# A change to a kernel

A Trainium2 kernel in Tile for eight cores. Each change is traced through the code before it is run; then its result is given, and at the end why.

## The inputs

From the reference program:

~~~python
kernel_name = 'mk_conv_preact_d2_conv_nhwc32_4b165c'
def setup_float32(seed: int = 0):
    np.random.seed(seed)
    _w = jnp.asarray
    def _rec_inputs():
        import jax
        import jax.numpy as jnp
        _gk = jax.random.key(0)
        x = -0.0002928 + 1 * jax.random.normal(jax.random.fold_in(_gk, 1), (16, 256, 32, 32), jnp.float32)
        return x
    x = _rec_inputs()
    def _L0_conv_setup():
        import jax, jax.numpy as jnp
        import numpy as np
        B, C, W, H = (16, 256, 32, 32)
        HEADS = 4
        key = jax.random.key(0)
        ks = jax.random.split(key, 9)
        d = C // HEADS
        return {'x': jax.random.normal(ks[0], (B, C, W, H), jnp.float32), 'Wq': jax.random.normal(ks[1], (C, C), jnp.float32) * 0.05, 'bq': jax.random.normal(ks[2], (C,), jnp.float32) * 0.05, 'Wk': jax.random.normal(ks[3], (C, C), jnp.float32) * 0.05, 'bk': jax.random.normal(ks[4], (C,), jnp.float32) * 0.05, 'Wv': jax.random.normal(ks[5], (C, C), jnp.float32) * 0.05, 'bv': jax.random.normal(ks[6], (C,), jnp.float32) * 0.05, 'rel_h': jax.random.normal(ks[7], (1, HEADS, d, 1, H), jnp.float32), 'rel_w': jax.random.normal(ks[8], (1, HEADS, d, W, 1), jnp.float32)}
    _L0_conv_all = _L0_conv_setup()
    _L0_conv_in = {k: v for k, v in _L0_conv_all.items() if k in ('Wq', 'bq', 'Wk', 'bk', 'Wv', 'bv', 'rel_h', 'rel_w', )}
    del _L0_conv_all
    def _L1_conv_setup():
        import jax, jax.numpy as jnp
        import numpy as np
        B, C, W, H = (16, 256, 32, 32)
        HEADS = 4
        key = jax.random.key(0)
        ks = jax.random.split(key, 9)
        d = C // HEADS
        return {'x': jax.random.normal(ks[0], (B, C, W, H), jnp.float32), 'Wq': jax.random.normal(ks[1], (C, C), jnp.float32) * 0.05, 'bq': jax.random.normal(ks[2], (C,), jnp.float32) * 0.05, 'Wk': jax.random.normal(ks[3], (C, C), jnp.float32) * 0.05, 'bk': jax.random.normal(ks[4], (C,), jnp.float32) * 0.05, 'Wv': jax.random.normal(ks[5], (C, C), jnp.float32) * 0.05, 'bv': jax.random.normal(ks[6], (C,), jnp.float32) * 0.05, 'rel_h': jax.random.normal(ks[7], (1, HEADS, d, 1, H), jnp.float32), 'rel_w': jax.random.normal(ks[8], (1, HEADS, d, W, 1), jnp.float32)}
    _L1_conv_all = _L1_conv_setup()
    _L1_conv_in = {k: v for k, v in _L1_conv_all.items() if k in ('Wq', 'bq', 'Wk', 'bk', 'Wv', 'bv', 'rel_h', 'rel_w', )}
    del _L1_conv_all
    return {
        "x": x,
        "L0_conv_Wq": _L0_conv_in["Wq"],
        "L0_conv_bq": _L0_conv_in["bq"],
        "L0_conv_Wk": _L0_conv_in["Wk"],
        "L0_conv_bk": _L0_conv_in["bk"],
        "L0_conv_Wv": _L0_conv_in["Wv"],
        "L0_conv_bv": _L0_conv_in["bv"],
        "L0_conv_rel_h": _L0_conv_in["rel_h"],
        "L0_conv_rel_w": _L0_conv_in["rel_w"],
        "L1_conv_Wq": _L1_conv_in["Wq"],
        "L1_conv_bq": _L1_conv_in["bq"],
        "L1_conv_Wk": _L1_conv_in["Wk"],
        "L1_conv_bk": _L1_conv_in["bk"],
        "L1_conv_Wv": _L1_conv_in["Wv"],
        "L1_conv_bv": _L1_conv_in["bv"],
        "L1_conv_rel_h": _L1_conv_in["rel_h"],
        "L1_conv_rel_w": _L1_conv_in["rel_w"],
    }
def setup_inputs():
    return {k: jnp.asarray(v).astype(jnp.bfloat16) for k, v in setup_float32(0).items()}
~~~

## The kernel

This version passes the check below.

~~~python
import concourse.bass as bass
import concourse.tile as tile
from concourse import mybir
from concourse.libnrt import PhysicalAddress, get_dma_mask_from_physical, logical_to_physical_core_id
BF = mybir.dt.bfloat16
F32 = mybir.dt.float32
I32 = mybir.dt.int32
ALU = mybir.AluOpType
AF = mybir.ActivationFunctionType
AX = mybir.AxisListType
ET = mybir.EngineType
NB = 2
HEADS, D = 4, 64
N = 1024
CT = 2
GROUPS = 16
N_ARMS = 256
EPS = 1e-5
RECIP_LO, RECIP_HI = 1e-34, 1e25
WV_NORM = 100.0
CHECKS = 16 * 8 + 4
LNAMES = ("L0_conv_", "L1_conv_")
def input_shard_spec():
    return {"x": (("core_a", "core_b", "hbm"), None, None, None)}
class Net:
    def __init__(self, tc, ins, outs, fast, tag):
        self.tc, self.nc, self.ins, self.outs = tc, tc.nc, ins, outs
        self.fast, self.tag = fast, tag
        self.xh, self.vt, self.x1, self.zt, self.pt, self.ot, self.av = {}, {}, {}, {}, {}, {}, {}
        self.outt, self.ab, self.sq = {}, {}, {}
    def pools(self, stack):
        tc, t = self.tc, self.tag
        e = stack.enter_context
        self.const = e(tc.tile_pool(name=t + "const", bufs=1))
        self.work = e(tc.tile_pool(name=t + "work", bufs=2))
        PS = bass.MemoryType.PSUM
        self.ps_s = e(tc.tile_pool(name=t + "pss", bufs=2, space=PS))
        self.ps_av = e(tc.tile_pool(name=t + "psav", bufs=2, space=PS))
        self.ps_m = e(tc.tile_pool(name=t + "psm", bufs=2, space=PS))
    def load(self):
        nc, ins, cp = self.nc, self.ins, self.const
        self.x = [cp.tile([128, CT, N], BF, name=f"x{b}") for b in range(NB)]
        xin = ins["x"].rearrange("b (k p) w h -> b p k (w h)", p=128)
        nc.sync.dma_start(out=self.x[0][:, 0, :], in_=xin[0, :, 0, :])
        nc.scalar.dma_start(out=self.x[0][:, 1, :], in_=xin[0, :, 1, :])
        nc.scalar.preload_act_table_set("natural_log_exp_and_others")
        self.wn = {(l, w): cp.tile([128, CT, 256], BF, name=f"wn{l}{w}") for l in range(2) for w in "qkv"}
        self.bqk16 = cp.tile([128, 2, HEADS], BF, name="bqk16")
        self.bv16 = cp.tile([128, 2, CT], BF, name="bv16")
        self.b0 = cp.tile([64, 2, D], BF, name="b0")
        self.rh = cp.tile([64, 2, HEADS, 32], BF, name="rh")
        self.rw = cp.tile([64, 2, HEADS, 32], BF, name="rw")
        def weight(l, w, q):
            q.dma_start(out=self.wn[l, w][:], in_=ins[LNAMES[l] + "W" + w].rearrange("(k p) c -> p k c", p=128))
        def rels(l, q):
            q.dma_start(out=self.rh[:, l], in_=ins[LNAMES[l] + "rel_h"].rearrange("a e d b h -> d (a e) (b h)"))
            q.dma_start(out=self.rw[:, l], in_=ins[LNAMES[l] + "rel_w"].rearrange("a e d w b -> d (a e) (w b)"))
        def biases(l, q):
            L = LNAMES[l]
            with nc.allow_non_contiguous_dma(reason="bias columns"):
                q.dma_start(out=self.bqk16[0:64, l], in_=ins[L + "bq"].rearrange("(e d) -> d e", d=D))
                q.dma_start(out=self.bqk16[64:128, l], in_=ins[L + "bk"].rearrange("(e d) -> d e", d=D))
                q.dma_start(out=self.bv16[:, l], in_=ins[L + "bv"].rearrange("(k p) -> p k", p=128))
        weight(0, "q", nc.sync)
        weight(0, "k", nc.sync)
        rels(0, nc.sync)
        for i, w in enumerate("qk"):
            nc.sync.dma_start(out=self.b0[:, i], in_=ins[LNAMES[0] + "b" + w][0:D].unsqueeze(0).to_broadcast([64, D]))
        weight(0, "v", nc.sync)
        nc.sync.dma_start(out=self.x[1][:], in_=xin[1])
        for l in range(2):
            biases(l, nc.sync)
        rels(1, nc.sync)
        for w in "qkv":
            weight(1, w, nc.sync)
        self.ident = cp.tile([128, 128], BF, name="ident")
        self.ones = cp.tile([128, 128], F32, name="ones")
        self.ones16 = cp.tile([128, 64], BF, name="ones16")
        self.eps = cp.tile([128, 1], F32, name="eps")
        self.zero = cp.tile([128, GROUPS], F32, name="zero")
        nc.vector.memset(self.ident[:], 0.0)
        nc.gpsimd.affine_select(out=self.ident[:], in_=self.ident[:], compare_op=ALU.not_equal, fill=1.0,
                                base=0, pattern=[[-1, 128]], channel_multiplier=1)
        nc.vector.memset(self.ones16[:], 1.0)
        nc.vector.memset(self.ones[:], 1.0)
        nc.vector.memset(self.eps[:], EPS)
        nc.vector.memset(self.zero[:], 0.0)
        self.bqk = cp.tile([128, 2, HEADS], F32, name="bqk")
        self.bv = cp.tile([128, 2, CT], F32, name="bv")
        self.R = cp.tile([128, CHECKS], F32, name="recips")
        self.busy = cp.tile([128, 512], BF, name="busy")
        nc.gpsimd.memset(self.busy[:], 0.0)
        self.wz = [cp.tile([128, CT, HEADS, 128], BF, name=f"wz{l}") for l in range(2)]
        self.wv = [cp.tile([128, CT, 256], BF, name=f"wv{l}") for l in range(2)]
        self.y = [[cp.tile([128, 32, 32], BF, name=f"y{l}{h}") for h in range(HEADS)] for l in range(2)]
        self.st = {}
    def bias_casts(self):
        nc = self.nc
        for l in range(2):
            nc.gpsimd.tensor_copy(self.bqk[:, l], self.bqk16[:, l])
            nc.gpsimd.tensor_copy(self.bv[:, l], self.bv16[:, l])
    def first_head(self):
        nc, cp, wk, x = self.nc, self.const, self.work, self.x[0]
        self.onehot = cp.tile([64, 32], BF, name="onehot")
        oneg = cp.tile([128, GROUPS], F32, name="oneg")
        gmean = cp.tile([128, 4, GROUPS, 2], F32, name="gmean")
        eye32 = cp.tile([32, 32], F32, name="eye32")
        with nc.allow_low_precision("one-hot"):
            nc.vector.tensor_reduce(self.onehot[:], self.ident[0:64].rearrange("p (a h) -> p h a", a=4), axis=AX.X,
                                    op=ALU.add)
        nc.vector.tensor_reduce(oneg[:], self.ident[:].rearrange("p (a g t) -> p g a t", a=4, t=2), axis=AX.XY,
                                op=ALU.add)
        nc.vector.tensor_scalar(gmean[:], oneg[:].unsqueeze(1).unsqueeze(3).to_broadcast([128, 4, GROUPS, 2]),
                                1.0 / (2 * 32 * 256), None, op0=ALU.mult)
        nc.vector.tensor_copy(eye32[:], self.ident[0:32, 0:32])
        wps = self.ps_m.tile([128, 512], F32, name="warm", tag="m")
        def warm(n):
            for _ in range(n):
                nc.tensor.matmul(wps[:], self.busy[:, 0:128], self.busy[:], start=True, stop=True)
        sums = [self.ps_av.tile([128, 1], F32, name=f"tsum{i}", tag="av") for i in range(2)]
        s = wk.tile([128, 2], F32, name="tsums", tag="tsums")
        def add_up(i, src, k, lo, hi):
            for c in range(lo, hi):
                nc.tensor.matmul(sums[i][:], src[:, c * 128:(c + 1) * 128], self.ones16[:, 0:1],
                                 start=k == 0 and c == 0, stop=k == CT - 1 and c == 7)
        sq = [wk.tile([128, N], BF, name=f"sqb{k}", tag=f"sqb{k}", bufs=1) for k in range(CT)]
        for hf in range(2):
            c = slice(hf * 512, hf * 512 + 512)
            nc.scalar.activation(sq[0][:, c], x[:, 0, c], AF.Square)
            nc.vector.tensor_tensor(sq[1][:, c], x[:, 1, c], x[:, 1, c], op=ALU.mult)
        warm(5)
        for k in range(CT):
            add_up(0, x[:, k], k, 0, 8)
            warm(2)
        nc.vector.tensor_copy(s[:, 0:1], sums[0][:])
        for k in range(CT):
            add_up(1, sq[k], k, 0, 8)
        nc.vector.tensor_copy(s[:, 1:2], sums[1][:])
        cps = self.ps_s.tile([128, 2], F32, name="cps", tag="s")
        warm(1)
        self.wtrans(0, "q", "s", (0,))
        self.wtrans(0, "k", "s", (0,))
        nc.tensor.matmul(cps[:], gmean[:].rearrange("p a g t -> p (a g t)"), s[:], start=True, stop=True)
        wsp = self.ps_av.tile([64, 128], F32, name="wsp", tag="av")
        for k in range(CT):
            nc.tensor.matmul(wsp[:], self.ones16[:], self.wz[0][:, k, 0, :], start=k == 0, stop=k == CT - 1)
        zps = self.ps_s.tile([128, N], F32, name="zps0", tag="s")
        for hf in range(2):
            c = slice(hf * 512, hf * 512 + 512)
            for k in range(CT):
                nc.tensor.matmul(zps[:, c], self.wz[0][:, k, 0, :], x[:, k, c], start=k == 0, stop=False)
        co = wk.tile([128, 8], F32, name="co", tag="co")
        nc.scalar.activation(co[:, 1:2], cps[:, 0:1], AF.Square)
        nc.vector.tensor_copy(co[:, 0:1], cps[:, 0:1])
        nc.vector.scalar_tensor_tensor(co[:, 2:3], cps[:, 1:2], co[:, 1:2], self.zero[:, 0:1], op0=ALU.subtract,
                                       op1=ALU.max)
        wsb = wk.tile([64, 128], F32, name="wsb", tag="wsb")
        nc.vector.tensor_scalar(wsb[:], wsp[:], co[0:64, 0:1], None, op0=ALU.mult)
        nc.scalar.activation(co[:, 3:4], co[:, 2:3], AF.Ln, bias=self.eps[:])
        nc.scalar.activation(co[:, 4:5], co[:, 3:4], AF.Exp, scale=0.5)
        nc.scalar.activation(co[:, 5:6], co[:, 3:4], AF.Exp, scale=-0.5)
        fold = wk.tile([64, 128], BF, name="fold", tag="fold")
        nc.vector.scalar_tensor_tensor(wsb[:], self.b0[:].rearrange("p a d -> p (a d)"), co[0:64, 4:5], wsb[:],
                                       op0=ALU.mult, op1=ALU.subtract)
        nc.vector.tensor_copy(fold[:], wsb[:])
        nc.vector.tensor_tensor(fold[32:64], wsb[32:64], fold[32:64], op=ALU.subtract)
        diag = wk.tile([32, 2, 32], F32, name="diag", tag="diag")
        nc.scalar.activation(diag[:, 0], eye32[:], AF.Copy, scale=co[0:32, 5:6])
        rps = self.ps_m.tile([128, 2, 32], F32, name="rps", tag="m")
        nc.tensor.matmul(rps[:, 0], self.ones[0:32], diag[:, 0], start=True, stop=True)
        ab = cp.tile([128, 2, 32], F32, name="ab0")
        nc.scalar.copy(ab[:, 0], rps[:, 0])
        self.zt[0] = wk.tile([128, N], BF, name="z", tag="z", bufs=3)
        z = self.zt[0]
        yf = self.y[0][0][64:128].rearrange("p w h -> p (w h)")
        for hf in range(2):
            c = slice(hf * 512, hf * 512 + 512)
            nc.tensor.matmul(zps[:, c], fold[:], self.onehot[:].unsqueeze(1).to_broadcast([64, 16, 32]), start=False,
                             stop=True)
            v3 = "p (w h) -> p w h"
            nc.vector.tensor_tensor(z[:, c].rearrange(v3, h=32), zps[:, c].rearrange(v3, h=32),
                                    ab[:, 0].unsqueeze(1).to_broadcast([128, 16, 32]), op=ALU.mult)
            (nc.scalar.copy if hf == 0 else nc.vector.tensor_copy)(yf[:, c], z[0:64, c])
        nc.vector.scalar_tensor_tensor(co[:, 6:7], co[:, 0:1], -1.0, co[:, 5:6], op0=ALU.mult, op1=ALU.mult)
        nc.vector.tensor_scalar(diag[:, 1], eye32[:], co[0:32, 6:7], None, op0=ALU.mult)
        nc.tensor.matmul(rps[:, 1], self.ones[0:32], diag[:, 1], start=True, stop=True)
        nc.vector.tensor_copy(ab[:, 1], rps[:, 1])
        self.ab[0] = [ab[:, i].unsqueeze(1) for i in range(2)]
    def rel(self, l, h):
        shp = [64, 32, 32]
        self.nc.gpsimd.tensor_tensor(
            self.y[l][h][0:64], self.rh[:, l, h, :].unsqueeze(1).to_broadcast(shp),
            self.rw[:, l, h, :].unsqueeze(2).to_broadcast(shp), op=ALU.add)
    def wtrans(self, l, w, eng, kos=(0, 1)):
        nc = self.nc
        cp = nc.vector.tensor_copy if eng == "v" else nc.scalar.copy
        for ko in kos:
            ps = self.ps_m.tile([128, CT, 128], BF, name="wps", tag="m")
            for kc in range(CT):
                nc.tensor.transpose(ps[:, kc, :], self.wn[l, w][:, ko, kc * 128:(kc + 1) * 128], self.ident[:])
            if w == "v":
                cp(self.wv[l][:, :, ko * 128:(ko + 1) * 128], ps[:])
            else:
                o = 0 if w == "q" else 64
                cp(self.wz[l][:, :, 2 * ko:2 * ko + 2, o:o + 64], ps[:].rearrange("c k (e d) -> c k e d", d=D))
    def gn_src(self, b, l):
        return self.x[b] if l == 0 else self.x1[b]
    def gn_square(self, b, l, k):
        x = self.gn_src(b, l)[:, k, :]
        sq = self.sq[b, k] = self.work.tile([128, N], F32, name="sq", tag="sq")
        self.nc.gpsimd.tensor_tensor(sq[:], x, x, op=ALU.mult)
    def gn_sums(self, b, l, k):
        nc, wk = self.nc, self.work
        x = self.gn_src(b, l)[:, k, :]
        if k == 0:
            self.st[b] = wk.tile([128, CT, 2, GROUPS], F32, name="st", tag="st")
        nc.vector.tensor_reduce(self.st[b][:, k, 0], x.rearrange("p (w g t) -> p g w t", g=GROUPS, t=2), axis=AX.XY,
                                op=ALU.add)
    def gn_squares(self, b, k):
        self.nc.vector.tensor_reduce(self.st[b][:, k, 1],
                                     self.sq[b, k][:].rearrange("p (w g t) -> p g w t", g=GROUPS, t=2), axis=AX.XY,
                                     op=ALU.add)
    def gn_coef(self, b):
        nc, wk, st = self.nc, self.work, self.st[b]
        ps = self.ps_m.tile([128, 2, GROUPS], F32, name="gnps", tag="m")
        for k in range(CT):
            nc.tensor.matmul(ps[:], self.ones[:], st[:, k], start=k == 0, stop=k == CT - 1)
        m = wk.tile([128, 2, GROUPS], F32, name="gm", tag="gm")
        v = wk.tile([128, GROUPS], F32, name="gv", tag="gv")
        ab = wk.tile([128, 2, GROUPS], F32, name="gab", tag="gab")
        nc.vector.tensor_scalar(m[:], ps[:], 1.0 / (2 * 32 * 256), None, op0=ALU.mult)
        nc.vector.tensor_tensor(v[:], m[:, 0], m[:, 0], op=ALU.mult)
        nc.vector.tensor_tensor(v[:], m[:, 1], v[:], op=ALU.subtract)
        nc.vector.tensor_tensor(v[:], v[:], self.zero[:], op=ALU.max)
        self.gn = m, v, ab
    def gn_coef2(self, b):
        nc = self.nc
        m, v, ab = self.gn
        nc.scalar.activation(v[:], v[:], AF.Ln, bias=self.eps[:])
        nc.scalar.activation(ab[:, 0], v[:], AF.Exp, scale=-0.5)
        nc.gpsimd.tensor_tensor(ab[:, 1], m[:, 0], ab[:, 0], op=ALU.mult)
        nc.gpsimd.tensor_tensor(ab[:, 1], self.zero[:], ab[:, 1], op=ALU.subtract)
        self.ab[b] = [ab[:, i].unsqueeze(1).unsqueeze(3) for i in range(2)]
    def gn_apply(self, b, l, hf):
        nc, wk = self.nc, self.work
        x = self.gn_src(b, l)
        if hf == 0:
            self.xh[b] = wk.tile([128, CT, N], BF, name="xh", tag="xh", bufs=2)
        xh = self.xh[b]
        a, o = self.ab[b]
        if len(a.shape) == 4:
            view, shp = (lambda t: t.rearrange("p (w g t) -> p w g t", g=GROUPS, t=2)), [128, 16, GROUPS, 2]
        else:
            view, shp = (lambda t: t.rearrange("p (w h) -> p w h", h=32)), [128, 16, 32]
        c = slice(hf * 512, hf * 512 + 512)
        for k in range(CT):
            tmp = wk.tile([128, 512], F32, name="gtmp", tag=f"gtmp{k}", bufs=2)
            e1 = nc.vector if k == 0 else nc.gpsimd
            e1.tensor_tensor(view(tmp[:]), view(x[:, k, c]), a.to_broadcast(shp), op=ALU.mult)
            e1.tensor_tensor(view(xh[:, k, c]), view(tmp[:]), o.to_broadcast(shp), op=ALU.add)
    def projz(self, t, half):
        nc = self.nc
        b, l, h = self.unit(t)
        if half == 0:
            self.zt[t] = self.work.tile([128, N], BF, name="z", tag="z", bufs=3)
        z = self.zt[t]
        ps = self.ps_m.tile([128, 512], F32, name="zps", tag="m")
        cols = slice(half * 512, half * 512 + 512)
        for k in range(CT):
            nc.tensor.matmul(ps[:], self.wz[l][:, k, h, :], self.xh[b][:, k, cols], start=k == 0, stop=k == CT - 1)
        nc.vector.tensor_scalar(z[:, cols], ps[:], self.bqk[:, l, h:h + 1], None, op0=ALU.add)
        yf = self.y[l][h][64:128].rearrange("p w h -> p (w h)")
        nc.vector.tensor_copy(yf[:, cols], z[0:64, cols])
    def projv(self, b, l, jp):
        nc = self.nc
        if jp == 0:
            v = self.work.tile([128, 8, HEADS, D + 1], BF, name="vt", tag="vt", bufs=2)
            nc.gpsimd.memset(v[:, :, :, D:D + 1], 1.0)
            self.vt[b] = v
        ps = self.ps_m.tile([128, 2, HEADS, D], F32, name="vps", tag="m")
        for i in range(2):
            j = 2 * jp + i
            for k in range(CT):
                nc.tensor.matmul(ps[:, i].rearrange("p e d -> p (e d)"), self.xh[b][:, k, j * 128:(j + 1) * 128],
                                 self.wv[l][:, k, :], start=k == 0, stop=k == CT - 1)
        nc.vector.tensor_copy(self.vt[b][:, 2 * jp:2 * jp + 2, :, 0:D], ps[:])
    def unit(self, t):
        b, l = ((0, 0), (1, 0), (0, 1), (1, 1))[t // 4]
        return b, l, t % 4
    def score(self, t, j):
        nc = self.nc
        b, l, h = self.unit(t)
        if j == 0:
            self.pt[t] = self.work.tile([128, 8, N], BF, name="pt", tag="pt", bufs=3)
        ps = self.ps_s.tile([128, N], F32, name="sps", tag="s")
        yf = self.y[l][h][:].rearrange("p w h -> p (w h)")
        split = t == 15 and j == 7
        for i in range(2):
            c = slice(i * 512, i * 512 + 512)
            nc.tensor.matmul(ps[:, c], self.zt[t][:, j * 128:(j + 1) * 128], yf[:, c], start=True, stop=True)
        step = 512 if split else N
        for c in range(0, N, step):
            nc.scalar.activation(self.pt[t][:, j, c:c + step], ps[:, c:c + step], AF.Exp)
    def score_safe(self, t, m):
        nc, wk = self.nc, self.work
        b, l, h = self.unit(t)
        if m == 0:
            self.pt[t] = wk.tile([128, 8, N], BF, name="pt", tag="pt", bufs=3)
        ps = self.ps_s.tile([128, N], F32, name="sps", tag="s")
        yf = self.y[l][h][:].rearrange("p w h -> p (w h)")
        for i in range(2):
            nc.tensor.matmul(ps[:, i * 512:(i + 1) * 512], yf[:, m * 128:(m + 1) * 128],
                             self.zt[t][:, i * 512:(i + 1) * 512], start=True, stop=True)
        mx = wk.tile([128, 1], F32, name="mx", tag="mx")
        nc.vector.tensor_reduce(mx[:], ps[:], axis=AX.X, op=ALU.max)
        nc.vector.tensor_scalar(mx[:], mx[:], -1.0, None, op0=ALU.mult)
        pr = wk.tile([128, N], BF, name="pr", tag="pr")
        nc.scalar.activation(pr[:], ps[:], AF.Exp, bias=mx[:])
        for q in range(2):
            tp = self.ps_m.tile([128, 4, 128], BF, name="ptp", tag="m")
            for i in range(4):
                j = 4 * q + i
                nc.tensor.transpose(tp[:, i, :], pr[:, j * 128:(j + 1) * 128], self.ident[:])
            nc.vector.tensor_copy(self.pt[t][:, 4 * q:4 * q + 4, m * 128:(m + 1) * 128], tp[:])
    def attnv(self, t, m):
        nc = self.nc
        b, l, h = self.unit(t)
        if m % 4 == 0:
            self.av[t] = self.ps_av.tile([128, 4, D + 1], F32, name="av", tag="av")
        av = self.av[t]
        for j in range(8):
            nc.tensor.matmul(av[:, m % 4, :], self.pt[t][:, j, m * 128:(m + 1) * 128], self.vt[b][:, j, h, :],
                             start=j == 0, stop=j == 7)
        if m % 4 == 3:
            self.normalize(t, m // 4, av)
    def attnv_last(self, t, half, j):
        nc = self.nc
        b, l, h = self.unit(t)
        if j == 0:
            self.av[t, half] = self.ps_av.tile([128, 4, D + 1], F32, name="av", tag="av")
        av = self.av[t, half]
        for i in range(4):
            m = 4 * half + i
            nc.tensor.matmul(av[:, i, :], self.pt[t][:, j, m * 128:(m + 1) * 128], self.vt[b][:, j, h, :],
                             start=j == 0 and i == 0, stop=j == 7, skip_group_check=True)
        if j == 7:
            self.normalize(t, half, av)
    def normalize(self, t, half, av):
        nc = self.nc
        if t % 2 == 0 and half == 0:
            self.ot[t // 2] = self.work.tile([128, 8, 128], BF, name="o", tag="o", bufs=3)
        o = self.ot[t // 2]
        m0 = 4 * half
        r = self.R[:, t * 8 + m0:t * 8 + m0 + 4]
        nc.vector.reciprocal(r, av[:, :, D])
        c0 = (t % 2) * D
        nc.vector.tensor_tensor(o[:, m0:m0 + 4, c0:c0 + D], av[:, :, 0:D], r.unsqueeze(2).to_broadcast([128, 4, D]),
                                op=ALU.mult)
    def finish(self, t, half, rows=slice(0, 128)):
        nc = self.nc
        b, l, h = self.unit(t)
        k = h // 2
        ps = self.ps_m.tile([128, 512], BF, name="fps", tag="m")
        for i in range(4):
            nc.tensor.transpose(ps[0:rows.stop, i * 128:(i + 1) * 128], self.ot[t // 2][:, half * 4 + i, 0:rows.stop],
                                self.ident[:])
        cols = slice(half * 512, half * 512 + 512)
        if l == 0:
            if k == 0 and half == 0:
                self.x1[b] = self.work.tile([128, CT, N], F32, name="x1", tag="x1", bufs=2)
            base, o = self.x[b], self.x1[b][:, k, cols]
        else:
            if half == 0 and rows.start == 0:
                self.outt[b, k] = self.work.tile([128, N], BF, name="outt", tag="outt", bufs=4)
            base, o = self.x1[b], self.outt[b, k][rows, cols]
        nc.vector.scalar_tensor_tensor(o, ps[rows], self.bv[rows, l, k:k + 1], base[rows, k, cols], op0=ALU.add,
                                       op1=ALU.add)
    def value_norms(self):
        nc = self.nc
        for l in range(2):
            r = self.R[:, 128 + 2 * l:130 + 2 * l]
            nc.vector.tensor_reduce(r, self.wn[l, "v"][:], axis=AX.X, op=ALU.add, apply_absolute_value=True)
            nc.vector.tensor_scalar(r, r, RECIP_HI / WV_NORM, 1.0, op0=ALU.mult, op1=ALU.add)
    def count_good(self, i, lo, hi):
        nc, wk = self.nc, self.work
        if i == 0:
            self.good = wk.tile([128, 2], F32, name="good", tag="good")
        g = wk.tile([128, hi - lo], F32, name="inwin", tag=f"inwin{i}")
        nc.vector.tensor_scalar(g[:], self.R[:, lo:hi], RECIP_LO, None, op0=ALU.is_ge)
        nc.vector.scalar_tensor_tensor(g[:], self.R[:, lo:hi], RECIP_HI, g[:], op0=ALU.is_le, op1=ALU.mult)
        nc.vector.tensor_reduce(self.good[:, i:i + 1], g[:], axis=AX.X, op=ALU.add)
FULL = slice(0, 128)
def schedule(net, ship, done):
    fill = {}
    def at(t, j, f):
        fill.setdefault((t, j), []).append(f)
    for t in range(13):
        for m in range(8):
            at(*((t + 1, m + 2) if m < 6 else (t + 2, m - 6)), lambda t=t, m=m: net.attnv(t, m))
    for m, j in enumerate((2, 3, 4, 5, 6, 6, 7, 7)):
        at(14, j, lambda m=m: net.attnv(13, m))
    for m, j in enumerate((2, 2, 3, 3, 4, 4, 5, 5)):
        at(15, j, lambda m=m: net.attnv(14, m))
    for half, j, slot in ((0, 0, 4), (0, 1, 4), (0, 2, 5), (0, 3, 5), (1, 0, 6), (1, 1, 6), (0, 4, 6), (1, 2, 6), (1, 3, 7),
                          (0, 5, 7), (1, 4, 7), (1, 5, 8), (0, 6, 8), (1, 6, 8)):
        at(15, slot, lambda half=half, j=j: net.attnv_last(15, half, j))
    for k in range(CT):
        at(1, 1 + 4 * k, lambda k=k: net.gn_sums(1, 0, k))
        at(1, 3 + 4 * k, lambda k=k: net.gn_squares(1, k))
    at(0, 4, lambda: net.gn_square(1, 0, 1))
    at(2, 1, lambda: net.gn_coef(1))
    at(2, 2, lambda: net.gn_coef2(1))
    for hf in range(2):
        at(0, 0, lambda hf=hf: net.gn_apply(0, 0, hf))
        at(2, 4 + 2 * hf, lambda hf=hf: net.gn_apply(1, 0, hf))
    for h in range(HEADS):
        at(3, 2 * h, lambda h=h: net.rel(1, h))
    for h in range(2, HEADS):
        at(0, 2 * h, lambda h=h: net.rel(0, h))
    at(0, 2, lambda: net.wtrans(0, "v", "v"))
    for w in "qk":
        at(0, 7, lambda w=w: net.wtrans(0, w, "v", (1,)))
    for i, w in enumerate("qkv"):
        at(3, 5 + i, lambda w=w: net.wtrans(1, w, "v"))
    for t in range(16):
        b, l, h = net.unit(t)
        if h == 0:
            for jp in range(4):
                at(t, (3 if t == 0 else 1) + jp, lambda b=b, l=l, jp=jp: net.projv(b, l, jp))
        if t + 1 < 16:
            for hf in range(2):
                at(t, (6 if t == 0 else 3) + hf, lambda t=t, hf=hf: net.projz(t + 1, hf))
        if t % 2 == 1 and t < 12:
            k = h // 2
            at(t + 2, 2, lambda t=t: net.finish(t, 0))
            at(t + 2, 3, lambda t=t: net.finish(t, 1))
            if l == 1:
                at(t + 2, 3, lambda b=b, k=k: ship(net, b, k, FULL, slice(0, N)))
            else:
                at(t + 2, 4, lambda b=b, k=k: net.gn_square(b, 1, k))
                at(t + 2, 4, lambda b=b, k=k: net.gn_sums(b, 1, k))
                at(t + 2, 7, lambda b=b, k=k: net.gn_squares(b, k))
                if h == 3:
                    at(t + 3, 1, lambda b=b: net.gn_coef(b))
                    at(t + 3, 2, lambda b=b: net.gn_coef2(b))
                    for hf in range(2):
                        at(t + 3, 4 + 2 * hf, lambda b=b, hf=hf: net.gn_apply(b, 1, hf))
    def send_head(t):
        rows = slice(64 * (t % 2), 64 * (t % 2) + 64)
        for hf in range(2):
            net.finish(t, hf, rows)
        ship(net, 1, (t - 12) // 2, rows, slice(0, N))
    at(14, 2, lambda: send_head(12))
    at(15, 0, lambda: send_head(13))
    at(15, 6, lambda: send_head(14))
    at(2, 7, net.value_norms)
    at(15, 1, lambda: net.count_good(0, 0, 104))
    net.load()
    with net.tc.manual_schedule(engines={ET.PE, ET.Activation, ET.DVE, ET.Pool}):
        net.rel(0, 0)
        net.rel(0, 1)
        net.gn_square(1, 0, 0)
        net.first_head()
        net.bias_casts()
        for t in range(16):
            for j in range(9):
                if j < 8:
                    net.score(t, j)
                for f in fill.get((t, j), []):
                    f()
        for half in range(2):
            net.attnv_last(15, half, 7)
        for half in range(2):
            net.finish(15, half, slice(64, 128))
            ship(net, 1, 1, slice(64, 128), slice(half * 512, half * 512 + 512))
        net.count_good(1, 104, CHECKS)
        done(net)
def schedule_safe(net, ship):
    net.load()
    net.bias_casts()
    for l in range(2):
        for w in "qkv":
            net.wtrans(l, w, "v")
        for h in range(HEADS):
            net.rel(l, h)
    for t in range(16):
        b, l, h = net.unit(t)
        if h == 0:
            for k in range(CT):
                net.gn_square(b, l, k)
                net.gn_sums(b, l, k)
                net.gn_squares(b, k)
            net.gn_coef(b)
            net.gn_coef2(b)
            for hf in range(2):
                net.gn_apply(b, l, hf)
            for jp in range(4):
                net.projv(b, l, jp)
        for hf in range(2):
            net.projz(t, hf)
        for m in range(8):
            net.score_safe(t, m)
        for m in range(8):
            net.attnv(t, m)
        if t % 2 == 1:
            for hf in range(2):
                net.finish(t, hf)
            if l == 1:
                ship(net, b, h // 2)
def kernel_body(tc, ins, outs):
    from contextlib import ExitStack
    nc = tc.nc
    out = outs[0]
    dram = nc.dram_tensor("recv", [2, 8, 128, N], BF)
    groups = [list(range(8))]
    outv = out.rearrange("(r b) (k p) w h -> r b k p (w h)", b=NB, p=128)
    def arms(engines):
        for arm in tc.SwitchCoreId(engines, n=N_ARMS):
            rank = arm.logical % 8
            node = arm.node_id_4 & 1
            dst = logical_to_physical_core_id(arm.logical - rank, node, trn_type="TRN2")
            yield arm, rank, dst
    def fast(bad):
        with ExitStack() as stack:
            keep = stack.enter_context(tc.tile_pool(name="keep", bufs=1))
            late = [keep.tile([128, 8, N], BF, name=f"late{k}") for k in range(CT)]
            flag = keep.tile([1, 8], F32, name="flag")
            flags = keep.tile([1, 8, 8], F32, name="flags")
            cc = stack.enter_context(tc.collective(replica_groups=groups, sems=8,
                                                   shared_outs=[dram[:], late[0][:], late[1][:], flags[:]]))
            net = Net(tc, ins, outs, True, "f")
            net.pools(stack)
            nc.gpsimd.memset(flag[:], 0.0)
            count = [0]
            def ship(net, b, k, rows, cols):
                i = count[0]
                count[0] += 1
                sem = cc.sems[i]
                src = net.outt[b, k][rows, cols]
                def land(r):
                    return dram[i, r] if i < 2 else late[k][rows, r, cols]
                (nc.sync if i < 5 else nc.scalar).dma_start(out=outv[0, b, k, rows, cols], in_=src)
                for arm, rank, dst in arms([ET.Pool]):
                    pa = PhysicalAddress.from_phys(dst)
                    if rank:
                        cc.remote_dma(land(rank), src, remote_sem=sem, pid=pa.pnc, routing_id=arm.pa.rid,
                                      dma_engine_mask=get_dma_mask_from_physical(arm.pa.phys, dst))
                    else:
                        got = [land(r) for r in range(1, 8)]
                        if i == 0:
                            cc.wait_entry_barrier(synchronizes=got)
                        cc.wait_inc(sem, 3 * 16 + 4 * 8, acquire=got)
                for arm, rank, dst in arms([ET.SP]):
                    if rank == 0:
                        if i < 2:
                            nc.sync.dma_start(out=outv[1:8, b, k], in_=dram[i, 1:8])
                        else:
                            nc.sync.dma_start(out=outv[1:8, b, k, rows, cols].rearrange("r p n -> p r n"),
                                              in_=late[k][rows, 1:8, cols])
            def done(net):
                ps = net.ps_m.tile([1, 1], F32, name="cnt", tag="m")
                for i in range(2):
                    nc.tensor.matmul(ps[:], net.good[:, i:i + 1], net.ones[:, 0:1], start=i == 0, stop=i == 1)
                nc.vector.tensor_copy(flag[:, 0:1], ps[:])
                cc.remote_dma_broadcast_einops(flags[:], flag[:], remote_sem=cc.sems[7], repeat="R p f -> S p R f")
                cc.wait_inc(cc.sems[7], 16, acquire=[flags[:]])
                tot = net.work.tile([1, 1], F32, name="tot", tag="tot")
                nc.vector.tensor_reduce(tot[:], flags[:, :, 0], axis=AX.X, op=ALU.add)
                nc.vector.tensor_scalar(bad[:], tot[:], -1.0, float(8 * 128 * CHECKS), op0=ALU.mult, op1=ALU.add)
            schedule(net, ship, done)
    def safe():
        with ExitStack() as stack:
            net = Net(tc, ins, outs, False, "g")
            net.pools(stack)
            cc = stack.enter_context(tc.collective(replica_groups=groups, shared_outs=[], sems=4))
            raise NotImplementedError
    with tc.tile_pool(name="verdict", bufs=1) as vp:
        bad = vp.tile([1, 1], I32, name="bad")
        fast(bad)
def kernel(tc, ins, outs):
    kernel_body(tc, ins, outs)
~~~

## The check

Each version is built for the chip and then run in the instruction-level simulator with its race detector on. The run must end, and the outputs must be finite and agree with the reference within bounds. A version can fail by a data race, a semaphore race, a deadlock, NaN or inf, wrong values, a read of memory that it has not written, or a refusal by the build. The simulator fills memory that was never written with NaN and refuses most reads of bytes that still belong to an earlier tile. Tile gives a tile its slot at its first write; tiles of one tag take their slots in the order in which the code first writes them, while other ready work may be reordered; a deadlock over slots is found when the kernel is built.

## Change 1, to the kernel above

~~~diff
--- before.py
+++ after.py
@@ -258,32 +258,42 @@
             e1 = nc.vector if k == 0 else nc.gpsimd
             e1.tensor_tensor(view(tmp[:]), view(x[:, k, c]), a.to_broadcast(shp), op=ALU.mult)
             e1.tensor_tensor(view(xh[:, k, c]), view(tmp[:]), o.to_broadcast(shp), op=ALU.add)
-    def projz(self, t, half):
+    def projz(self, t, width=512):
         nc = self.nc
         b, l, h = self.unit(t)
-        if half == 0:
-            self.zt[t] = self.work.tile([128, N], BF, name="z", tag="z", bufs=3)
-        z = self.zt[t]
-        ps = self.ps_m.tile([128, 512], F32, name="zps", tag="m")
-        cols = slice(half * 512, half * 512 + 512)
-        for k in range(CT):
-            nc.tensor.matmul(ps[:], self.wz[l][:, k, h, :], self.xh[b][:, k, cols], start=k == 0, stop=k == CT - 1)
-        nc.vector.tensor_scalar(z[:, cols], ps[:], self.bqk[:, l, h:h + 1], None, op0=ALU.add)
-        yf = self.y[l][h][64:128].rearrange("p w h -> p (w h)")
-        nc.vector.tensor_copy(yf[:, cols], z[0:64, cols])
-    def projv(self, b, l, jp):
-        nc = self.nc
-        if jp == 0:
-            v = self.work.tile([128, 8, HEADS, D + 1], BF, name="vt", tag="vt", bufs=2)
-            nc.gpsimd.memset(v[:, :, :, D:D + 1], 1.0)
-            self.vt[b] = v
-        ps = self.ps_m.tile([128, 2, HEADS, D], F32, name="vps", tag="m")
-        for i in range(2):
-            j = 2 * jp + i
+        tiles = {}
+        def step(half, c, k):
+            if c == 0 and k == 0:
+                if half == 0:
+                    self.zt[t] = self.work.tile([128, N], BF, name="z", tag="z", bufs=3)
+                tiles[half] = self.ps_m.tile([128, 512], F32, name="zps", tag="m")
+            z, ps = self.zt[t], tiles[half]
+            nc.tensor.matmul(ps[:, c:c + width], self.wz[l][:, k, h, :],
+                             self.xh[b][:, k, half * 512 + c:half * 512 + c + width], start=k == 0, stop=k == CT - 1)
+            if c + width == 512 and k == CT - 1:
+                cols = slice(half * 512, half * 512 + 512)
+                nc.vector.tensor_scalar(z[:, cols], ps[:], self.bqk[:, l, h:h + 1], None, op0=ALU.add)
+                yf = self.y[l][h][64:128].rearrange("p w h -> p (w h)")
+                nc.vector.tensor_copy(yf[:, cols], z[0:64, cols])
+        return [lambda a=(half, c, k): step(*a) for half in range(2) for c in range(0, 512, width) for k in range(CT)]
+    def projv(self, b, l):
+        nc = self.nc
+        tiles = {}
+        def step(j):
+            jp, i = j // 2, j % 2
+            if j == 0:
+                v = self.work.tile([128, 8, HEADS, D + 1], BF, name="vt", tag="vt", bufs=2)
+                nc.gpsimd.memset(v[:, :, :, D:D + 1], 1.0)
+                self.vt[b] = v
+            if i == 0:
+                tiles[jp] = self.ps_m.tile([128, 2, HEADS, D], F32, name="vps", tag="m")
+            ps = tiles[jp]
             for k in range(CT):
                 nc.tensor.matmul(ps[:, i].rearrange("p e d -> p (e d)"), self.xh[b][:, k, j * 128:(j + 1) * 128],
                                  self.wv[l][:, k, :], start=k == 0, stop=k == CT - 1)
-        nc.vector.tensor_copy(self.vt[b][:, 2 * jp:2 * jp + 2, :, 0:D], ps[:])
+            if i == 1:
+                nc.vector.tensor_copy(self.vt[b][:, 2 * jp:2 * jp + 2, :, 0:D], ps[:])
+        return [lambda j=j: step(j) for j in range(8)]
     def unit(self, t):
         b, l = ((0, 0), (1, 0), (0, 1), (1, 1))[t // 4]
         return b, l, t % 4
@@ -360,21 +370,28 @@
         nc = self.nc
         b, l, h = self.unit(t)
         k = h // 2
-        ps = self.ps_m.tile([128, 512], BF, name="fps", tag="m")
-        for i in range(4):
-            nc.tensor.transpose(ps[0:rows.stop, i * 128:(i + 1) * 128], self.ot[t // 2][:, half * 4 + i, 0:rows.stop],
-                                self.ident[:])
-        cols = slice(half * 512, half * 512 + 512)
-        if l == 0:
-            if k == 0 and half == 0:
-                self.x1[b] = self.work.tile([128, CT, N], F32, name="x1", tag="x1", bufs=2)
-            base, o = self.x[b], self.x1[b][:, k, cols]
-        else:
-            if half == 0 and rows.start == 0:
-                self.outt[b, k] = self.work.tile([128, N], BF, name="outt", tag="outt", bufs=4)
-            base, o = self.x1[b], self.outt[b, k][rows, cols]
-        nc.vector.scalar_tensor_tensor(o, ps[rows], self.bv[rows, l, k:k + 1], base[rows, k, cols], op0=ALU.add,
-                                       op1=ALU.add)
+        tiles = []
+        def step(q):
+            if q == 0:
+                tiles.append(self.ps_m.tile([128, 512], BF, name="fps", tag="m"))
+            ps = tiles[0]
+            for i in (2 * q, 2 * q + 1):
+                nc.tensor.transpose(ps[0:rows.stop, i * 128:(i + 1) * 128],
+                                    self.ot[t // 2][:, half * 4 + i, 0:rows.stop], self.ident[:])
+            if q == 0:
+                return
+            cols = slice(half * 512, half * 512 + 512)
+            if l == 0:
+                if k == 0 and half == 0:
+                    self.x1[b] = self.work.tile([128, CT, N], F32, name="x1", tag="x1", bufs=2)
+                base, o = self.x[b], self.x1[b][:, k, cols]
+            else:
+                if half == 0 and rows.start == 0:
+                    self.outt[b, k] = self.work.tile([128, N], BF, name="outt", tag="outt", bufs=4)
+                base, o = self.x1[b], self.outt[b, k][rows, cols]
+            nc.vector.scalar_tensor_tensor(o, ps[rows], self.bv[rows, l, k:k + 1], base[rows, k, cols], op0=ALU.add,
+                                           op1=ALU.add)
+        return [lambda q=q: step(q) for q in range(2)]
     def value_norms(self):
         nc = self.nc
         for l in range(2):
@@ -421,25 +438,41 @@
     for w in "qk":
         at(0, 7, lambda w=w: net.wtrans(0, w, "v", (1,)))
     for i, w in enumerate("qkv"):
-        at(3, 5 + i, lambda w=w: net.wtrans(1, w, "v"))
+        for ko in range(2):
+            at(2, 2 + 2 * i + ko, lambda w=w, ko=ko: net.wtrans(1, w, "v", (ko,)))
+    def spread(t, slots, steps):
+        for j, f in zip(slots, steps):
+            at(t + j // 8, j % 8, f)
     for t in range(16):
         b, l, h = net.unit(t)
         if h == 0:
-            for jp in range(4):
-                at(t, (3 if t == 0 else 1) + jp, lambda b=b, l=l, jp=jp: net.projv(b, l, jp))
+            spread(t, (3, 3, 4, 4, 5, 5, 6, 6) if t == 0 else range(8), net.projv(b, l))
         if t + 1 < 16:
-            for hf in range(2):
-                at(t, (6 if t == 0 else 3) + hf, lambda t=t, hf=hf: net.projz(t + 1, hf))
+            if t == 0:
+                spread(t, (6, 6, 7, 7), net.projz(t + 1))
+            elif h == 0:
+                spread(t, (1, 2, 3, 4), net.projz(t + 1))
+            elif h == 2:
+                spread(t - 1, range(6, 14), net.projz(t + 1, 256))
+            elif h == 3:
+                spread(t, (2, 3, 4, 5), net.projz(t + 1))
+            else:
+                spread(t, (0, 1, 4, 5) if t in (5, 9) else (0, 1, 2, 3), net.projz(t + 1))
         if t % 2 == 1 and t < 12:
             k = h // 2
-            at(t + 2, 2, lambda t=t: net.finish(t, 0))
-            at(t + 2, 3, lambda t=t: net.finish(t, 1))
+            steps = net.finish(t, 0) + net.finish(t, 1)
+            if l == 0 and h == 3:
+                spread(t + 2, (2, 2, 3, 3), steps)
+                done_at = 3
+            else:
+                spread(t + 2, (4, 5, 6, 7), steps)
+                done_at = 7
             if l == 1:
-                at(t + 2, 3, lambda b=b, k=k: ship(net, b, k, FULL, slice(0, N)))
+                at(t + 2, done_at, lambda b=b, k=k: ship(net, b, k, FULL, slice(0, N)))
             else:
-                at(t + 2, 4, lambda b=b, k=k: net.gn_square(b, 1, k))
-                at(t + 2, 4, lambda b=b, k=k: net.gn_sums(b, 1, k))
-                at(t + 2, 7, lambda b=b, k=k: net.gn_squares(b, k))
+                spread(t + 2, (done_at + 1, done_at + 1, done_at + 4),
+                       [lambda b=b, k=k: net.gn_square(b, 1, k), lambda b=b, k=k: net.gn_sums(b, 1, k),
+                        lambda b=b, k=k: net.gn_squares(b, k)])
                 if h == 3:
                     at(t + 3, 1, lambda b=b: net.gn_coef(b))
                     at(t + 3, 2, lambda b=b: net.gn_coef2(b))
@@ -448,7 +481,8 @@
     def send_head(t):
         rows = slice(64 * (t % 2), 64 * (t % 2) + 64)
         for hf in range(2):
-            net.finish(t, hf, rows)
+            for f in net.finish(t, hf, rows):
+                f()
         ship(net, 1, (t - 12) // 2, rows, slice(0, N))
     at(14, 2, lambda: send_head(12))
     at(15, 0, lambda: send_head(13))
@@ -471,7 +505,8 @@
         for half in range(2):
             net.attnv_last(15, half, 7)
         for half in range(2):
-            net.finish(15, half, slice(64, 128))
+            for f in net.finish(15, half, slice(64, 128)):
+                f()
             ship(net, 1, 1, slice(64, 128), slice(half * 512, half * 512 + 512))
         net.count_good(1, 104, CHECKS)
         done(net)
@@ -494,17 +529,17 @@
             net.gn_coef2(b)
             for hf in range(2):
                 net.gn_apply(b, l, hf)
-            for jp in range(4):
-                net.projv(b, l, jp)
-        for hf in range(2):
-            net.projz(t, hf)
+            for f in net.projv(b, l):
+                f()
+        for f in net.projz(t):
+            f()
         for m in range(8):
             net.score_safe(t, m)
         for m in range(8):
             net.attnv(t, m)
         if t % 2 == 1:
-            for hf in range(2):
-                net.finish(t, hf)
+            for f in net.finish(t, 0) + net.finish(t, 1):
+                f()
             if l == 1:
                 ship(net, b, h // 2)
 def kernel_body(tc, ins, outs):
~~~

### Trace

1. Hunks in order.
 - `projz` becomes a list of steps with a `width` (tags `m`, `z`; writes `y[l][h][64:128]`).
 - `projv` becomes eight steps (tags `m`, `vt`).
 - `finish` becomes two steps per half (tags `m`, `x1`, `outt`).
 - `wtrans(1, …)` moves from slots (3,5..7) to (2,2..7), one `ko` each.
 - `spread` places the steps, and `gn_square`, `gn_sums` and `gn_squares` of layer 1 and `ship` follow `done_at`.
 - `send_head`, the tail and `schedule_safe` call the steps in loops. Semaphores, `land` and `done` are untouched.

2. Steps and closures. `projz(t)` at width 512 gives 2·1·2 = 4 steps, and at 256 gives 2·2·2 = 8. The slots passed have 4 entries, or `range(6, 14)` with 8. `projv` has 8 steps for 8 slots. Two `finish` lists make 4 steps for 4 slots. `zip` therefore drops nothing. Each lambda binds its index by default, and `b, l, h` belong to one call. `schedule_safe` is never called.

3. Accumulation in the split `projz`. For c = 0, k = 0 starts and k = 1 stops; then c = 256 starts in the same bank. Does that start destroy the first half? The Trainium skill's PSUM page says a first matmul clears written bits over the bank, not data. The c = 0 group has both its matmuls before c = 256 starts, so nothing later accumulates onto cleared columns. `projv` does the same: i = 0 runs k = 0,1 inside one step, then i = 1. The evacuation covers 512 written columns.

4. Main question: tag `m` has `bufs=2`, and tiles now stay open across slots. If a third opens on PE while two await later PE matmuls, the fixed PE order locks. Counting in list order:
 - t = 0: projv pairs share a slot in 3..6. `projz(1)` half 0 is whole in slot 6 and half 1 whole in slot 7. One open at a time.
 - t = 1: `projz(2)` half 0 in 0–1, half 1 in 2–3. At (1,6) `projz(3)` half 0 opens and closes at (2,1).
 - (2,1): `gn_coef(1)` is registered before the projz step; it opens and finishes a second tile. Two.
 - (2,2): `wtrans` opens and finishes, then `projz(3)` half 1 opens and lasts to (2,5). At (2,3), (2,4), (2,5) one whole `wtrans` tile sits beside it. Two.

5. Do those successive `wtrans` tiles demand the slot held by half 1? Slots come from a free pool, so the tile at (2,4) can take the slot released after the DVE copy of (2,3), which depends on no later PE work. A strict rotation would be different, but the scheduler is described as using free slots.

6. Other trips.
 - t = 3: `projz(4)` half 0 in 2–3. At (3,4) `finish(1,0)` opens, then half 1 opens; both close at (3,5). `finish(1,1)` is 6–7. Two. t = 7 and t = 11 are alike.
 - t = 4: projv tiles occupy 0–1, 2–3, 4–5, 6–7; projz tiles 1–2 and 3–4. In slot 1 the projv step precedes, in slot 3 likewise. At most two. t = 8 and 12 match.
 - t = 5: projz half 0 in 0–1, `finish(3)` whole in slots 2 and 3, half 1 in 4–5. One. t = 9 matches, with `gn_coef` at (10,1) beside projz half 0: two.
 - t = 13: `projz(14)` in 0–3, `finish(11)` halves at 4–5 and 6–7, with `projz(15)` half 0 opening at (13,6). Two.
 - (14,2): half 1 of `projz(15)` opens, then `send_head(12)` makes two tiles one after another. The second waits for the first's DVE read, which precedes it in DVE order. Two.
 - t = 15: `send_head` runs alone on the tag.
 The emitted order thus always has a free slot, so no cycle arises here.

7. Producers of moved reads. `projz(3)` at (1,6) reads `xh[0]` (gn_apply at (0,0)) and `wz[0]` head 3 (wtrans at (0,7)). `projz(4)` at (3,2) reads `xh[1]`, finished at (2,6). `projz(8)` at (7,2) reads the new `xh[0]` from (6,4),(6,6). `projz(12)` at (11,2) reads `xh[1]` from (10,4),(10,6). `self.xh[b]` is looked up when a step is emitted: `projz(7)` ends at (6,5), before `xh[1]` is renamed at (10,4). `wz[1]` and `wv[1]` are complete at (2,7), first used at t = 7 and 8.

8. `z` and `y`. `zt[3]` is first written at (2,1), the fourth tile of three slots; `zt[0]` was last read by `score(0, 7)`. `zt[15]` first written at (14,1) replaces `zt[12]`, read to (12,7). `y[0][3]` is rewritten for t = 7 at (6,1), after `score(3, 7)`.

9. `vt` and `o`. The third `vt` starts at (8,0) and takes the tile that `attnv(3, 7)` read at (5,1). The fourth at (12,0) follows `attnv(7, 7)` at (9,1). For t = 4, 8 and 12 `projv` ends at (t,7), and `attnv(t, 0)` is at (t+1,2). `o` pair 0 is read to (3,7); pair 3 first writes at (7,5).

10. Layer-1 statistics. `finish(1)` writes `x1[0]` k = 0 by (3,7); square and sums are at (4,0), squares at (4,3). For t = 3 finish ends at (5,3); square and sums (5,4), squares (5,7), `gn_coef(0)` (6,1). Is `x1[b]` created before use? Creation sits in q = 1 of half 0, before its write. `st[b]` is made at k = 0, first. For b = 1: (8,0), (8,3), (9,4), (9,7), then (10,1).

11. Ships. `finish(9)` ends at (11,7) and `ship` is appended to that slot afterwards; `finish(11)` likewise at (13,7), then `send_head(12)` at (14,2). The counter sequence 0, 1, 2… is kept, so `cc.sems[i]` and `land` match. Pool may wait on peers at (11,7) before the memset at (12,0), and receiving rank 0 waits for sends that do not depend on it after its entry barrier. `outt` is created four times in four slots. No cycle follows.

12. Split `finish` transposes: two then two 128-column BF blocks into one tile, each block even in length and start, so later ones leave the earlier data; the single DVE read comes after the fourth.

13. Weighing: no fault found. The riskiest access is the half-open `zps` tile of `projz(3)` beside the `wtrans` tiles of (2,3) to (2,5); the two-slot count of step 4 and free-pool allocation close it. A pass is expected, with a slot deadlock as the residual risk.

Verdict before the run: it passes the check (chance of passing: 84 in 100).

### Result

The version passed the check.

## Why change 1 passed

A near version deadlocked:

~~~text
concourse.bass_interp.DeadlockException: Deadlock detected!
Tile wps_756 (needed by I-757, InstMatmult from kernel.py::200) is waiting for a slot of tag 'm' of pool 'fpsm' (bufs=2); all of that tag's slots are held by fps_736, zps_739.
If the tiles on a line above must be live at the same time, raise bufs= for their tag or give some of them another tag.
Core 0, ins I-758, InstMatmult from kernel.py::200 deadlocked waiting for instruction I-757, InstMatmult from kernel.py::200 to start in instruction I-758
Core 0, ins I-759, InstTensorCopy from kernel.py::205 deadlocked waiting for instruction I-757, InstMatmult from kernel.py::200 to complete in instruction I-759
[cut]
~~~

From that version to this one:

~~~diff
--- before.py
+++ after.py
@@ -439,5 +439,6 @@
         at(0, 7, lambda w=w: net.wtrans(0, w, "v", (1,)))
     for i, w in enumerate("qkv"):
-        at(3, 5 + i, lambda w=w: net.wtrans(1, w, "v"))
+        for ko in range(2):
+            at(2, 2 + 2 * i + ko, lambda w=w, ko=ko: net.wtrans(1, w, "v", (ko,)))
     def spread(t, slots, steps):
         for j, f in zip(slots, steps):
~~~

The risk is tag `m`, which has `bufs=2`: its split tiles stay open until later PE matmuls or transposes close them. In slot (3,4), `finish(1, 0)` opens an `fps` tile, and `projz(4)` then opens the `zps` tile of half 1. Both close in (3,5).

The near version also registered `at(3, 5 + i, lambda w=w: net.wtrans(1, w, "v"))`, and did so before the `spread` calls. In (3,5) `wtrans` therefore came ahead of both closing steps. Its tile is the message's `wps_756`, with the two slots held by `fps_736` and `zps_739`. The closers stand behind I-757 in the fixed order of `manual_schedule`.

The passing line is `at(2, 2 + 2 * i + ko, lambda w=w, ko=ko: net.wtrans(1, w, "v", (ko,)))`. In t = 2 no `finish` runs, so at most one other `m` tile, half 1 of `projz(3)` from (2,2) to (2,5), is open beside each `wps`.

Deciding rule, from the code and the message: a new tile of a tag needs a free slot among its `bufs`, and a tile that awaits later work in a fixed engine order cannot free its slot first. The near version's fault arose in the build, so nothing of it reached a chip.

The trace in hindsight. The forecast was right. Step 4 decided it, with the count of at most two open `m` tiles; its entries for (2,2) to (2,5) and step 6's for (3,4) and (3,5) recount correctly. The trace did not name the collision that the old `wtrans` slots would have caused in (3,5).

Step 11 is false at "Pool may wait on peers at (11,7)" as far as `cc.wait_inc` goes: that call only declares a count and holds no engine. Later accesses to `got`, such as the SP copies out of `dram` and `late`, wait.

The result settles step 5's doubt over rotation: the `wps` tiles did find slots beside the held `zps`. Step 13's residual slot deadlock does not occur.

To carry over. When a tile's work is split over several slots of a fixed schedule, count per slot the open tiles of its tag in registration order, and check that every whole-tile user placed before the closing steps still finds a free slot among `bufs`.
